# A change to a kernel

A Trainium2 kernel in raw Bass. Each change is traced through the code before it is run; then its result is given, and at the end why.

## The kernel

This version passes the check below. Parts that the changes do not touch are left out, as marked.

~~~python
from contextlib import ExitStack
import concourse.bass as bass
from concourse import mybir
P = 128
F32 = mybir.dt.float32
F32R = mybir.dt.float32r
I32 = mybir.dt.int32
ALU = mybir.AluOpType
ACT = mybir.ActivationFunctionType
AX = mybir.AxisListType
NEG = -1.0e30
LN_EPS = 1e-5
L2_EPS2 = 1e-24
HEADS, DH = 8, 64
QK_SCALE = 8.0
FMAX_DMA = 16
def wait(eng, semaphore, value):
    if isinstance(value, int) and value <= 0:
        return
    eng.wait_ge(semaphore, value)
def wait_apart(eng, passed, *waits):
    for semaphore, value in waits:
        wait(eng, semaphore, value)
    eng.sem_inc(passed, 1)
def build(nc, x, ctx_in, mask, g_xattn, g_ffn, Wq, bq, Wk, bk, Wv, bv, ln_gamma, ln_beta,
          wqkv, q_scale, k_scale, wo, ln_g, ln_b, w1, b1, w2, b2, rot_tab, win_mask, ident_in, shift_in, out):
    NB, S, D = x.shape
    T = S // P
    KC = D // P
    DEPTH = wqkv.shape[0]
    INNER = HEADS * DH
    PAIRS = HEADS // 2
    HID = w2.shape[1]
    HC = (HID + P - 1) // P
    HT = HID - (HC - 1) * P
    hrows = [P] * (HC - 1) + [HT]
    HF = HID - HT
    GT = P // 2
    W1C = 2 * HF + GT + HT
    STEPS = DEPTH * NB
    XSCALE = float(D) ** -0.5
    YTC = S + 3
    NS, SB = 4, 3
    assert S == 2 * P and D == 2 * P and DEPTH == 2
    xmid = nc.dram_tensor("xmid", [NB, P, T * D], F32, kind="Internal").ap()
    ystream = nc.dram_tensor("ystream", [STEPS, P, T * D], F32, kind="Internal").ap()
    st = ExitStack()
    with st:
        def sb(name, shape, dt=F32):
            return st.enter_context(nc.sbuf_tensor(name, shape, dt))
        def sem(name):
            return st.enter_context(nc.semaphore(name))
# ... lines 53 to 55 left out
        w2_hl = [sb(f"w2_{n}", [P, HC, D], F32R) for n in ("hi", "lo")]
# ... lines 57 to 73 left out
        XTILES = 17
# ... lines 75 to 112 left out
        hrs = sb("hrs", [P, T])
        hmr = sb("hmr", [P, T])
        table_touch = sb("table_touch", [P, 2])
        hn = sb("hn", [P, T, D])
        hT = [sb(f"hT_{n}", [P, KC, S], F32R) for n in ("hi", "lo")]
        gl = sb("gl", [P, 2, S])
        u_pair = sb("u_pair", [P, 2, S])
        hn_flat = hn[:].rearrange("p t d -> p (t d)")
        u_full = [u_pair[:, 0, :], u_pair[:, 1, :], hn_flat[:, 0:S], hn_flat[:, S:2 * S]]
        u = [sb(f"u_{n}", [P, HC, S], F32R) for n in ("hi", "lo")]
        ps = st.enter_context(nc.psum_tensor("ps", [P, 8, 512], F32))
        def bank(i):
            return ps[:, i, :]
        def halves(i):
            return ps[:, i, :].rearrange("p (t n) -> p t n", t=2)
        ident_loaded, wx_in, cst_in, rot_in, cst2_in, wa_in, wb_in = (
            sem(n) for n in ("ident_loaded", "wx_in", "cst_in", "rot_in", "cst2_in", "wa_in", "wb_in"))
        w_high, w_ready, w2_ready = sem("w_high"), sem("w_ready"), sem("w2_ready")
        b1_mm, b1_done, w1_scaled = sem("b1_mm"), sem("b1_done"), sem("w1_scaled")
        zeros_set, nhalf_set, tanh_done, prep_done = sem("zeros_set"), sem("nhalf_set"), sem("tanh_done"), sem("prep_done")
        touch_set, q1_done, u_last = sem("touch_set"), sem("q1_done"), sem("u_last")
        dve_passed, pool_passed = sem("dve_passed"), sem("pool_passed")
        x_loaded, c_loaded, m_loaded, xres_loaded = (
            sem(n) for n in ("x_loaded", "c_loaded", "m_loaded", "xres_loaded"))
        xmid_stored, y_stored = sem("xmid_stored"), sem("y_stored")
        stats, var, eps_add, rstd_done = (
            [sem(f"{n}_{k}") for k in ("x", "ctx", "mid")] for n in ("stats", "var", "eps", "rstd"))
        (xn_done, c_tr, xn_tr, cT_done, xnT_done, k_mm, q_mm, v_mm, kT_x, qT_x,
         v_x, s_mm, mb_done, smax, nbx, exp_x, rlx, p_tr, pT_x, ctx_mm, xc_done, tn_done, tg_done,
         xmid_done, xrb_done, y_done_x) = (sem(n) for n in (
             "xn_done", "c_tr", "xn_tr", "cT_done", "xnT_done", "k_mm", "q_mm",
             "v_mm", "kT_x", "qT_x", "v_x", "s_mm", "mb_done", "smax", "nbx", "exp_x", "rlx", "p_tr",
             "pT_x", "ctx_mm", "xc_done", "tn_done", "tg_done", "xmid_done", "xrb_done", "y_done_x"))
        ynext_in, yres_in, xm_in, res_stored = (
            sem(n) for n in ("ynext_in", "yres_in", "xm_in", "res_stored"))
        (y_tr, sh_mm, yT_high, yT_done, qk_mm, v_mm2, sq_done, ss_done, ssc_done, rn_done, rot_done, sum_done, ksum_done,
         ks_done, v_done, o_high, hT_high, u_raw, u_high, qk_tr, q_done, k_done, s_mm2, mn_done, e_done, rl_done,
# ... lines 150 to 158 left out
        def rows(ap):
            return ap.rearrange("(t p) d -> p t d", p=P)
        def flat(t):
            return t[:].rearrange("p t d -> p (t d)")
        def run_x(eng, turn, between=lambda b: None):
            turn(0, True, False, False, True)
            between(1)
# ... lines 166 to 176 left out
        VPIECES = FIRST + PIECES - LAST_W2
        def raws(l):
            if l == 0:
                return [turned[:].rearrange("p (k n) -> p k n", k=KC), kT[:], w1_raw, w2_raw]
            return [wqkv_raw, wo_raw, w1_raw, w2_raw]
        def pieces(l, first):
            full = raws(l)
            found = []
# ... lines 185 to 195 left out
        def run_steps(eng, step):
            step(0, 0, None)
            step(1, 0, 0)
            with eng.Fori(2, NB) as s:
                step(s, 0, 0)
            step(NB, 1, 0)
            with eng.Fori(NB + 1, STEPS - 1) as s:
                step(s, 1, 1)
            step(STEPS - 1, 1, 1)
            step(STEPS, None, 1)
        @block.sync
        def _(sp):
            def load_x(b):
                sp.dma_start(x_in, rows(x[b])).then_inc(x_loaded, 16)
            def load_c(b):
                sp.dma_start(c_in, rows(ctx_in[b])).then_inc(c_loaded, 16)
            def load_m(b):
                sp.dma_start(m_in, rows(mask[b])).then_inc(m_loaded, 16)
# ... lines 214 to 245 left out
            def load_layer(l, part):
# ... lines 247 to 251 left out
                else:
# ... lines 253 to 255 left out
                    sp.dma_start(w2_to[:, 0:HC - 1, :],
                                 w2[l, 0:HID - HT, :].rearrange("(c p) n -> p c n", p=P)).then_inc(wb_in, 16)
                    sp.dma_start(w2_to[0:HT, HC - 1, :], w2[l, HID - HT:HID, :]).then_inc(wb_in, 16)
            def load_constants(which):
                for dst, src in which:
                    sp.dma_start(dst, src, allow_slow_non_contiguous=True).then_inc(cst2_in, 16)
            def turn(b, project, weigh, finish, ahead):
                if isinstance(b, int) and b == NB + 1:
                    load_constants(small[12:][12:])
                if ahead:
                    sp.wait_ge(xn_done, T * (b + 1))
                    load_x(b + 1)
                if isinstance(b, int) and b == NB - 1:
                    first_input()
                if finish:
                    wait(sp, xmid_done, b - 2)
                    sp.dma_start(x_res, rows(x[b - 2])).then_inc(xres_loaded, 16)
                if ahead:
                    sp.wait_ge(c_tr, b + 1)
                    load_c(b + 1)
                if finish:
                    sp.wait_ge(xmid_done, b - 1)
                    sp.dma_start(xmid[b - 2], arena[:, 15, :]).then_inc(xmid_stored, 16)
                    sp.wait_ge(y_done_x, T * (b - 1))
                    sp.dma_start(ystream[b - 2], arena[:, 16, :]).then_inc(y_stored, 16)
                if ahead:
                    sp.wait_ge(mb_done, b + 1)
                    load_m(b + 1)
                if isinstance(b, int) and b < 2:
                    load_layer(0, b)
                if isinstance(b, int) and b == 1:
                    for dst, src in small[7:12]:
                        sp.dma_start(dst, src, allow_slow_non_contiguous=True).then_inc(rot_in, 16)
                if isinstance(b, int) and NB - 1 <= b <= NB:
                    n = 6 * (b - NB + 1)
                    load_constants(small[12:][n:n + 6])
            def first_input():
                sp.wait_ge(y_stored, 16)
                sp.dma_start(flat(y_next), ystream[0]).then_inc(ynext_in, 16)
            run_x(sp, turn)
            sp.wait_ge(y_stored, 16 * NB)
            sp.wait_ge(xmid_stored, 16 * NB)
            def step(s, la, lf):
                f = s - 1
                if isinstance(s, int) and s == 0:
# ... lines 301 to 326 left out
        def _(pe):
            mm = nc.tensor.matmul
            def transpose_rows(src, b):
                for k in range(KC):
                    for t in range(T):
                        last = nc.tensor.transpose(bank(b)[:, k * S + t * P:k * S + t * P + P],
                                                   src[:, t, k * P:(k + 1) * P], ident[:])
                return last
            def split_product(out, lhsT, rhs, start, stop):
                for i, (a, b) in enumerate(((0, 0), (0, 1), (1, 0))):
                    last = mm(out, lhsT(a), rhs(b), start=(start and i == 0), stop=(stop and i == 2))
                return last
            pe.wait_ge(ident_loaded, 16)
            def project_T(w, src, b, done):
                for m in range(KC):
                    for k in range(KC):
                        last = mm(bank(b)[:, m * S:(m + 1) * S], w[:, k, m * P:(m + 1) * P],
                                  src[:, k, :], start=(k == 0), stop=(k == KC - 1))
                last.then_inc(done, 1)
            def score(b):
                pe.wait_ge(kT_x, KC * (b + 1))
                pe.wait_ge(qT_x, KC * (b + 1))
                wait(pe, smax, T * b)
                for qt in range(T):
                    for k in range(KC):
                        last = mm(bank(5)[:, qt * S:(qt + 1) * S], xqT[:, k, qt * P:(qt + 1) * P],
                                  xkT[:, k, :], start=(k == 0), stop=(k == KC - 1))
                last.then_inc(s_mm, 1)
            def transpose_probs(b):
                pe.wait_ge(exp_x, T * (b + 1))
                wait(pe, pT_x, b)
                for kt in range(T):
                    for qt in range(T):
                        last = nc.tensor.transpose(bank(6)[:, kt * S + qt * P:kt * S + qt * P + P],
                                                   xp[:, qt, kt * P:(kt + 1) * P], ident[:])
                last.then_inc(p_tr, 1)
            def weigh_values(b):
                pe.wait_ge(pT_x, b + 1)
                pe.wait_ge(v_x, b + 1)
                wait(pe, xc_done, T * b)
                for qt in range(T):
                    for kt in range(T):
                        last = mm(bank(7)[:, qt * D:(qt + 1) * D], xpT[:, kt, qt * P:(qt + 1) * P],
                                  xv[:, kt, :], start=(kt == 0), stop=(kt == T - 1))
                last.then_inc(ctx_mm, 1)
            def turn(b, project, weigh, finish, ahead):
                if not project:
                    return
                if project:
                    pe.wait_ge(c_loaded, 16 * (b + 1))
                    wait(pe, cT_done, b)
                    transpose_rows(c_in, 0).then_inc(c_tr, 1)
                    pe.wait_ge(xn_done, T * (b + 1))
                    wait(pe, xnT_done, b)
                    transpose_rows(xn, 1).then_inc(xn_tr, 1)
                if weigh:
                    score(b - 1)
                if project:
                    if isinstance(b, int) and b == 0:
                        pe.wait_ge(wx_in, 48)
                    pe.wait_ge(cT_done, b + 1)
                    wait(pe, kT_x, KC * b)
                    project_T(wk_sb, cT, 2, k_mm)
                    wait(pe, v_x, b)
                    for t in range(T):
                        for k in range(KC):
                            last = mm(bank(4)[:, t * D:(t + 1) * D], cT[:, k, t * P:(t + 1) * P],
                                      wv_sb[:, k, :], start=(k == 0), stop=(k == KC - 1))
                    last.then_inc(v_mm, 1)
                if weigh:
                    transpose_probs(b - 1)
                if project:
                    pe.wait_ge(xnT_done, b + 1)
                    wait(pe, qT_x, KC * b)
                    project_T(wq_sb, xnT, 3, q_mm)
                if weigh:
                    weigh_values(b - 1)
# ... lines 404 to 408 left out
            def up_parts(c):
                if c < HC - 1:
                    return [(c * P, P, 0), (HF + c * P, P, 1)]
                return [(2 * HF, GT + HT, 0)]
            def bias_products(l):
                pe.wait_ge(wb_in, 16 * WB_PARTS * (l + 1))
                pe.wait_ge(mn_done, T * (HEADS * NB * l + HEADS - 2))
                for c in range(HC):
                    for o, r, n in up_parts(c):
                        for k in range(KC):
                            last = mm(ps[0:r, 2, n * HC + c:n * HC + c + 1],
                                      w1_raw[:, k, o:o + r], lgb[:, l, 1, k:k + 1],
                                      start=(k == 0), stop=(k == KC - 1))
                last.then_inc(b1_mm, 1)
            def step(s, la, lf):
                f = s - 1
                def project(t, parts):
# ... lines 426 to 435 left out
                    for j in parts:
                        if j == 2:
                            if t == 0:
                                wait(pe, x1_done, s)
                            else:
                                wait(pe, o_done, PAIRS * s)
                        if t == 0 and isinstance(s, int) and s in (0, NB):
                            pe.wait_ge(w_ready, VPIECES * la + j + 1)
                        o = bank(i + j) if j < 2 else bank(2 + 4 * t)
                        for k in range(KC):
                            c0 = k * YTC - k + t * P
                            last = split_product(o, lambda a: yT[a][:, c0:c0 + P],
                                                 lambda a: wqkv_hl[a][:, k, j * INNER:(j + 1) * INNER],
                                                 k == 0, k == KC - 1)
                        last.then_inc((qk_mm, qk_mm, v_mm2)[j], 1)
                def up(c):
                    i = 5 + c % 2
                    if c == 0:
                        pe.wait_ge(hT_done, s)
                        if lf == 1 or (isinstance(s, int) and s == 1):
                            pe.wait_ge(w_ready, VPIECES * (lf + 1))
                            pe.wait_ge(w2_ready, 2 * (lf + 1))
                    if c < 2:
                        pe.wait_ge(o_done, PAIRS * s)
                        if c == 1 and la is not None:
                            pe.wait_ge(v_done, T * (s + 1))
                    else:
                        pe.wait_ge(u_raw, HC * f + c - 1)
                    for o, r, n in up_parts(c):
                        for k in range(KC):
                            last = split_product(ps[0:r, i, n * S:(n + 1) * S],
                                                 lambda a: w1_hl[a][:, k, o:o + r], lambda a: hT[a][:, k, :],
                                                 k == 0, k == KC - 1)
                    last.then_inc(up_mm, 1)
                def tr_heads(t, j):
                    i = 0 if t == 0 else 3
                    if j == 0:
                        pe.wait_ge(sq_done, 2 * (T * s + t + 1))
                    if j == 0:
                        pe.wait_ge(ks_done, T * s + t + 1)
                    for c in range(PAIRS):
                        last = nc.tensor.transpose(bank(i + j)[:, c * P:(c + 1) * P],
                                                   t1[:, t, j * INNER + c * P:j * INNER + (c + 1) * P],
                                                   ident[:])
                    last.then_inc(qk_tr, 1)
                def scores_own(pair):
                    for h in (2 * pair, 2 * pair + 1):
                        if h >= SB:
                            pe.wait_ge(mn_done, T * (HEADS * s + h - SB + 1))
                    for h in (2 * pair, 2 * pair + 1):
                        r = slice(h % 2 * DH, h % 2 * DH + DH)
                        mm(bank(h % SB)[:, 0:P], qT[r, pair, 0:P], kT[r, pair, 0:P], start=True, stop=True)
                def scores_both(pair):
                    for h in (2 * pair, 2 * pair + 1):
                        r = slice(h % 2 * DH, h % 2 * DH + DH)
                        mm(bank(h % SB)[:, P:3 * P], qT[r, pair, P:S], kT[r, pair, :], start=True, stop=True)\
                            .then_inc(s_mm2, 1)
                def tr_probs(h):
                    b, p = bank(3 + h % 2), pr[:, h % NS, :]
                    pe.wait_ge(pn_done, T * (HEADS * s + h + 1))
                    if h >= 2:
                        pe.wait_ge(pT_done, HEADS * s + h - 1)
                    nc.tensor.transpose(b[:, 0:P], p[:, 2 * P:3 * P], ident[:])
                    nc.tensor.transpose(b[:, P:2 * P], p[:, 0:P], ident[:])
                    nc.tensor.transpose(b[:, 2 * P:3 * P], p[:, P:2 * P], ident[:]).then_inc(pt_tr, 1)
                def weighted(pair):
                    b = bank(5 + pair % 2)
                    pe.wait_ge(pT_done, HEADS * s + 2 * pair + 2)
                    if pair >= 2:
                        pe.wait_ge(o_done, PAIRS * s + pair - 1)
                    elif lf is not None:
                        pe.wait_ge(u_done, HC * s)
                    for j in range(2):
                        h = 2 * pair + j
                        mm(b[j * DH:(j + 1) * DH, 0:S], vs[:, 0, h * DH:(h + 1) * DH], pT[:, h % 4, P:3 * P],
                           start=True, stop=False)
                    for j in range(2):
                        h = 2 * pair + j
                        mm(b[j * DH:(j + 1) * DH, P:S], vs[:, 1, h * DH:(h + 1) * DH], pT[:, h % 4, 0:P],
                           start=False, stop=True).then_inc(pv_mm, 1)
                def down(n):
                    t, c = n // HC, n % HC
                    if t == 0:
                        pe.wait_ge(u_done, HC * f + c + 1)
                    last = split_product(bank(7)[:, t * D:(t + 1) * D], lambda a: u[a][:, c, t * P:(t + 1) * P],
                                         lambda a: w2_hl[a][:, c, :], c == 0, c == HC - 1)
                    if n == T * HC - 1:
                        last.then_inc(dn_mm, 1)
                def shift_rows():
                    pe.wait_ge(x1_done, s)
                    wait(pe, res_done, f)
                    o = bank(7)[:, 0:T * P].rearrange("p (t n) -> p t n", t=T)
                    mm(o[:, 0, :], shift[:, 0:P], x1[:, 0, P:D], start=True, stop=True)
                    mm(o[:, 1, :], shift[:, 0:P], x1[:, 1, P:D], start=True, stop=False)
                    mm(o[:, 1, :], shift[:, P:2 * P], x1[:, 0, P:D], start=False, stop=True).then_inc(sh_mm, 1)
                A, F = la is not None, lf is not None
                first = isinstance(s, int) and s == 0
                if first:
                    score(NB - 1)
                if A:
                    project(0, (0,))
                if F:
                    shift_rows()
                if A:
# ... lines 540 to 570 left out
                def downs(upto):
                    nonlocal n
                    while F and n < upto:
                        down(n)
                        n += 1
# ... lines 576 to 605 left out
                if A:
# ... lines 607 to 610 left out
                    for t in range(T):
                        for c in range(PAIRS):
                            last = split_product(bank(2)[:, t * D:(t + 1) * D],
                                                 lambda a: oT[a][:, c, t * P:(t + 1) * P],
                                                 lambda a: wo_hl[a][:, c, :], c == 0, c == PAIRS - 1)
                    last.then_inc(wo_mm, 1)
            run_steps(pe, step)
        @block.scalar
        def _(act):
            A = nc.scalar.activation
            def high_parts(l, first, which=slice(None)):
                act.wait_ge(wa_in if first else wb_in, 16 * (2 if first else WB_PARTS) * (l + 1))
                if l:
                    act.wait_ge(wo_mm if first else dn_mm, NB)
                for i, (full, high, low) in list(enumerate(pieces(l, first)))[which]:
                    if not first and i >= LAST_W2 - FIRST:
                        act.wait_ge(w1_scaled, KC * l + i + 1 - (LAST_W2 - FIRST))
                    A(high, full, ACT.Copy).then_inc(w_high, 1)
            def turn(b, project, weigh, finish, ahead):
                def projected(i):
                    mm_done, done, dst, j = ((k_mm, kT_x, xkT, 1), (q_mm, qT_x, xqT, 0))[i]
                    act.wait_ge(mm_done, b + 1)
                    wait(act, s_mm, b)
                    if isinstance(b, int) and b == 0:
                        act.wait_ge(cst_in, 16 * 7)
                    for m in range(KC):
                        A(dst[:, m, :], halves(2 + i)[:, m, :], ACT.Identity,
                          bias=bqk[:, j, m:m + 1]).then_inc(done, 1)
                if project:
                    act.wait_ge(c_tr, b + 1)
                    wait(act, v_mm, b)
                    A(cT, halves(0), ACT.Copy).then_inc(cT_done, 1)
                    act.wait_ge(xn_tr, b + 1)
                    wait(act, q_mm, b)
                    A(xnT, halves(1), ACT.Copy).then_inc(xnT_done, 1)
                last_projection = isinstance(b, int) and b == NB - 1
                if last_projection:
                    high_parts(0, True, slice(0, 2))
                if weigh:
                    act.wait_ge(nbx, b)
                    wait(act, rlx, b - 1)
                    wait(act, p_tr, b - 1)
                    for t in range(T):
                        A(xp[:, t, :], xs[:, t, :], ACT.Exp, bias=xnb[:, t:t + 1], scale=XSCALE,
                          accum_out=xl[:, t:t + 1]).then_inc(exp_x, 1)
                if project:
                    projected(0)
                if weigh:
                    act.wait_ge(p_tr, b)
                    wait(act, ctx_mm, b - 1)
                    A(xpT, halves(6), ACT.Copy).then_inc(pT_x, 1)
                if last_projection:
                    high_parts(0, True, slice(2, 3))
                if project:
                    projected(1)
                if last_projection:
                    high_parts(0, True, slice(3, 4))
            def evac_yT(n):
                act.wait_ge(y_tr, n)
                dst = yT[0][:].rearrange("p (k c) -> p k c", c=YTC)[:, :, 0:S]
                A(dst, halves(0), ACT.Copy).then_inc(yT_high, 1)
            def between(b):
                if b == 1:
                    A(tg[:], g_in[:], ACT.Tanh).then_inc(tanh_done, 1)
                    act.wait_ge(touch_set, 1)
                if b == NB:
                    act.wait_ge(zeros_set, ZEROS)
                    evac_yT(1)
            run_x(act, turn, between)
            def step(s, la, lf):
                f = s - 1
                def squares(t, j):
                    act.wait_ge(qk_mm, 2 * (T * s + t) + j + 1)
                    wait(act, ss_done, 2 * (T * s + t) + j - 1)
                    i = 0 if t == 0 else 3
                    A(sqb[:, j * INNER:(j + 1) * INNER], bank(i + j), ACT.Square).then_inc(sq_done, 1)
                def values(t):
                    act.wait_ge(v_mm2, T * s + t + 1)
                    wait(act, pv_mm, HEADS * s)
                    A(vs[:, t, :], bank(2 + 4 * t), ACT.Copy).then_inc(v_done, 1)
                def gelu(c):
                    act.wait_ge(up_mm, HC * f + c + 1)
                    wait(act, u_raw, HC * f + max(0, c - 1))
                    r = hrows[c]
                    if c < HC - 1:
                        A(gl[:, c % 2, :], ps[:, 5 + c % 2, S:2 * S], ACT.Gelu,
                          bias=b1_sb[:, lf, 1, c:c + 1]).then_inc(gl_done, 1)
                    else:
                        A(gl[0:r, c % 2, :], ps[GT:GT + r, 5 + c % 2, 0:S], ACT.Gelu,
                          bias=b1_sb[GT:GT + r, lf, 1, c:c + 1]).then_inc(gl_done, 1)
                def high_u(c):
                    act.wait_ge(u_raw, HC * f + c + 1)
                    r = hrows[c]
                    A(u[0][0:r, c, :], u_full[c % 4][0:r, :], ACT.Copy).then_inc(u_high, 1)
                def queries_T():
                    act.wait_ge(qk_tr, 2 * T * s + 1)
                    wait(act, s_mm2, HEADS * s)
                    A(qT[:, :, 0:P], bank(0).rearrange("p (c n) -> p c n", c=PAIRS), ACT.Copy).then_inc(q_done, 1)
                def keys_T(t):
                    i = 0 if t == 0 else 3
                    act.wait_ge(qk_tr, 2 * (T * s + t) + 2)
                    A(kT[:, :, t * P:(t + 1) * P], bank(i + 1).rearrange("p (c n) -> p c n", c=PAIRS),
                      ACT.Copy).then_inc(k_done, 1)
                def exps(h):
                    act.wait_ge(mn_done, T * (HEADS * s + h + 1))
                    if h >= NS:
                        act.wait_ge(pt_tr, HEADS * s + h - NS + 1)
                    wait(act, rl_done, HEADS * s)
                    for t, (a, b) in enumerate(((0, P), (P, 3 * P))):
                        A(pr[:, h % NS, a:b], sm[:, h % NS, a:b], ACT.Exp, bias=mn[:, h, t:t + 1],
                          scale=-1.0, accum_out=ls[:, h, t:t + 1]).then_inc(e_done, 1)
                def probs_T(h):
                    act.wait_ge(pt_tr, HEADS * s + h + 1)
                    wait(act, pv_mm, HEADS * s + (h - 2 if h % 2 == 0 else h - 3) if h >= 4 else HEADS * s)
                    A(pT[:, h % 4, :], bank(3 + h % 2)[:, 0:3 * P], ACT.Copy).then_inc(pT_done, 1)
                def heads_out(pair):
                    act.wait_ge(pv_mm, HEADS * s + 2 * pair + 2)
                    wait(act, wo_mm, s)
                    A(oT[0][:, pair, :], bank(5 + pair % 2)[:, 0:S], ACT.Copy).then_inc(o_high, 1)
                if isinstance(s, int) and s == NB:
                    high_parts(1, True)
                def normalise_rows():
                    act.wait_ge(sh_mm, s)
                    act.wait_ge(hshift_done, s)
                    wait(act, h_tr, f)
                    wait(act, u_done, HC * f)
                    for t in range(T):
                        for i, half in enumerate((x1[:, t, 0:P], bank(7)[:, t * P:(t + 1) * P])):
                            last = A(hn[:, t, i * P:(i + 1) * P], half, ACT.Identity,
                                     bias=hmr[:, t:t + 1], scale=hrs[:, t:t + 1])
                    last.then_inc(hn_done, 1)
                if la is not None:
                    squares(0, 0)
# ... lines 744 to 750 left out
                if lf is not None:
                    act.wait_ge(h_tr, s)
                    wait(act, up_mm, HC * f)
                    A(hT[0][:], halves(7), ACT.Copy).then_inc(hT_high, 1)
                    A(table_touch[:, 1:2], table_touch[:, 0:1], ACT.Gelu)
                if la is not None:
# ... lines 757 to 795 left out
        def _(dve):
            V = nc.vector
            V.memset(nhalf[:], -0.5).then_inc(nhalf_set, 1)
            V.memset(table_touch[:], 0.0).then_inc(touch_set, 1)
            def statistics(kind, n, values):
                for t in range(T):
                    V.bn_stats(xst[:, kind, t, :], values[:, t, :]).then_inc(stats[kind], 1)
                for t in range(T):
                    wait_apart(dve, dve_passed, (stats[kind], T * n + t + 1))
                    V.bn_aggr(xmv[:, kind, t, :], xst[:, kind, t, :]).then_inc(var[kind], 1)
            def normalised(kind, n, dst, src, done):
                dve.wait_ge(rstd_done[kind], n + 1)
                for t in range(T):
                    V.tensor_scalar(dst[:, t, :], src[:, t, :], xmv[:, kind, t, 0:1], xrs[:, kind, t:t + 1],
                                    ALU.subtract, ALU.mult).then_inc(done, 1)
            def context(b):
                dve.wait_ge(ctx_mm, b + 1)
                dve.wait_ge(rlx, b + 1)
                wait(dve, tg_done, b)
                for t in range(T):
                    V.tensor_scalar(xc[:, t, :], halves(7)[:, t, :], xrl[:, t:t + 1], None,
                                    ALU.mult).then_inc(xc_done, 1)
                dve.wait_ge(xc_done, T * (b + 1))
                statistics(1, b, xc)
            def gate_context(b):
                normalised(1, b, xc, xc, tn_done)
                dve.wait_ge(tn_done, T * (b + 1))
                V.tensor_tensor(xc, xc, gam_bc[:].unsqueeze(1).to_broadcast([P, T, D]),
                                ALU.mult).then_inc(tg_done, 1)
            def add_context(b):
                dve.wait_ge(tg_done, b + 1)
                dve.wait_ge(xrb_done, b + 1)
                wait(dve, xmid_stored, 16 * b)
                V.tensor_tensor(x_mid, xc, x_res, ALU.add).then_inc(xmid_done, 1)
                dve.wait_ge(xmid_done, b + 1)
                statistics(2, b, x_mid)
            def normalise_mid(b):
                wait(dve, y_stored, 16 * b)
                normalised(2, b, y_new, x_mid, y_done_x)
            def turn(b, project, weigh, finish, ahead):
                if not weigh and finish:
                    return
                if finish:
                    context(b - 2)
                if weigh:
                    dve.wait_ge(v_mm, b)
                    V.tensor_tensor(xv, halves(4), bv_bc[:].unsqueeze(1).to_broadcast([P, T, D]),
                                    ALU.add).then_inc(v_x, 1)
                if weigh:
                    wait_apart(dve, dve_passed, (s_mm, b), (mb_done, b),
                               (exp_x, T * (b - 1)))
                    for t in range(T):
                        V.tensor_tensor_reduce(xs[:, t, :], halves(5)[:, t, :], mbias[:, t, :], 1.0, NEG,
                                               ALU.add, ALU.max, xmx[:, t:t + 1]).then_inc(smax, 1)
                    dve.wait_ge(smax, T * b)
                    V.tensor_scalar(xnb[:], xmx[:], -XSCALE, None, ALU.mult).then_inc(nbx, 1)
                if finish:
                    gate_context(b - 2)
                if project:
                    dve.wait_ge(m_loaded, 16 * (b + 1))
                    wait(dve, smax, T * b)
                    V.tensor_scalar(mbias, m_in, 0, NEG, ALU.is_equal, ALU.mult).then_inc(mb_done, 1)
                if finish:
                    add_context(b - 2)
                if weigh:
                    dve.wait_ge(exp_x, T * b)
                    wait(dve, xc_done, T * (b - 1))
                    V.reciprocal(xrl[:], xl[:]).then_inc(rlx, 1)
                if ahead:
                    dve.wait_ge(x_loaded, 16 * (b + 2))
                    statistics(0, b + 1, x_in)
                if isinstance(b, int) and b == NB:
                    low_parts(0, True, slice(2, FIRST))
                if finish:
                    normalise_mid(b - 2)
                if ahead:
                    dve.wait_ge(xn_tr, b + 1)
                    normalised(0, b + 1, xn, x_in, xn_done)
            def low_parts(l, first, which=slice(None)):
                for i, (full, high, low) in list(enumerate(pieces(l, first)))[which]:
                    dve.wait_ge(w_high, PIECES * l + (0 if first else FIRST) + i + 1)
                    V.tensor_tensor(low, full, high.bitcast(F32), ALU.subtract).then_inc(w_ready, 1)
            def fold_offset(l):
                dve.wait_ge(b1_mm, l + 1)
                sums = ps[:, 2, 0:2 * HC].rearrange("p (h c) -> p h c", h=2)
                V.tensor_tensor(b1_sb[:, l, :, 0:HC - 1], b1_sb[:, l, :, 0:HC - 1], sums[:, :, 0:HC - 1],
                                ALU.add).then_inc(b1_done, 1)
                for half, q in enumerate((0, GT)):
                    b = b1_sb[q:q + HT, l, half, HC - 1:HC]
                    V.tensor_tensor(b, b, sums[q:q + HT, 0, HC - 1:HC], ALU.add).then_inc(b1_done, 1)
            def low_yT(n):
                dve.wait_ge(yT_high, n)
                hi, lo = (p[:].rearrange("p (k c) -> p k c", c=YTC)[:, :, 0:S] for p in yT)
                V.tensor_tensor(lo, halves(0), hi.bitcast(F32), ALU.subtract).then_inc(yT_done, 1)
            def between(b):
                if b == 2:
                    dve.wait_ge(tanh_done, 1)
                    V.tensor_scalar(gam_bc[:], gam_bc[:], tg[:, 0:1], None, ALU.mult).then_inc(prep_done, 1)
                    V.tensor_scalar(bet_bc[:], bet_bc[:], tg[:, 0:1], None, ALU.mult).then_inc(prep_done, 1)
                    dve.wait_ge(prep_done, 2)
                if b == NB:
                    low_parts(0, True, slice(0, 2))
                    dve.wait_ge(zeros_set, ZEROS)
                    low_yT(1)
# ... lines 900 to 904 left out
            H = DH // 2
            dve.wait_ge(prep_done, 2 + 3 * DEPTH)
            def step(s, la, lf):
                f = s - 1
                def norms(t, j):
                    dve.wait_ge(sq_done, 2 * (T * s + t) + j + 1)
                    wait(dve, rn_done, T * (s - 1) + t + 1 if not isinstance(s, int) or s else 0)
                    V.tensor_reduce(ss[:, t, j * HEADS:(j + 1) * HEADS],
                                    sqb[:, j * INNER:(j + 1) * INNER].rearrange("p (h d) -> p h d", d=DH),
                                    AX.X, ALU.add).then_inc(ss_done, 1)
                def turned_parts(t):
                    i = 0 if t == 0 else 3
                    qk = ps[:, i:i + 2, :].rearrange("p a (h d) -> p a h d", d=DH)
                    return (qk, *(b.rearrange("p (a h d) -> p a h d", a=2, d=DH) for b in (t1[:, t, :], t2)))
                def rotate_cos(t):
                    wait(dve, qk_tr, 2 * (T * (s - 1) + t + 1) if not isinstance(s, int) or s else 0)
                    qk, a1, _ = turned_parts(t)
                    tc = tc_sb[la][:, t].unsqueeze(2).to_broadcast([P, 2, HEADS, DH])
                    V.tensor_tensor(a1, qk, tc, ALU.mult)
                def rotate_sin(t):
                    wait(dve, sum_done, T * s + t)
                    wait(dve, ksum_done, s + t)
                    qk, _, a2 = turned_parts(t)
                    ts = ts_sb[la][:, t].unsqueeze(2).to_broadcast([P, 2, HEADS, DH])
                    V.tensor_tensor(a2[:, :, :, 0:H], qk[:, :, :, H:DH], ts[:, :, :, 0:H], ALU.mult)
                    V.tensor_tensor(a2[:, :, :, H:DH], qk[:, :, :, 0:H], ts[:, :, :, H:DH], ALU.mult)\
                        .then_inc(rot_done, 1)
                def add_queries(t):
                    dve.wait_ge(rot_done, T * s + t + 1)
                    V.tensor_tensor(t1[:, t, 0:INNER], t1[:, t, 0:INNER], t2[:, 0:INNER],
                                    ALU.add).then_inc(sum_done, 1)
                def add_both(t):
                    dve.wait_ge(rot_done, T * s + t + 1)
                    V.tensor_tensor(t1[:, t, :], t1[:, t, :], t2, ALU.add).then_inc(sum_done, 1)
                def scale_heads(t):
                    dve.wait_ge(sum_done, T * s + t + 1)
                    if t == 0:
                        dve.wait_ge(ksum_done, s + 1)
                    dve.wait_ge(rn_done, T * s + t + 1)
                    heads = t1[:, t, :].rearrange("p (h d) -> p h d", d=DH)
                    by = rn[:, t, :].unsqueeze(2).to_broadcast([P, 2 * HEADS, DH])
                    V.tensor_tensor(heads, heads, by, ALU.mult).then_inc(ks_done, 1)
                def low_hT():
                    dve.wait_ge(hT_high, s)
                    V.tensor_tensor(hT[1][:], halves(7), hT[0][:].bitcast(F32), ALU.subtract).then_inc(hT_done, 1)
                def gated(c):
                    dve.wait_ge(gl_done, HC * f + c + 1)
                    wait(dve, dn_mm, f)
                    if c >= 4:
                        dve.wait_ge(u_done, HC * f + c - 3)
                    r = hrows[c]
                    V.scalar_tensor_tensor(u_full[c % 4][0:r, :], ps[0:r, 5 + c % 2, 0:S],
                                           b1_sb[0:r, lf, 0, c:c + 1], gl[0:r, c % 2, :],
                                           ALU.add, ALU.mult).then_inc(u_raw, 1)
                def high_last_u():
                    c, r = HC - 1, hrows[HC - 1]
                    dve.wait_ge(u_raw, HC * s)
                    V.tensor_copy(u[0][0:r, c, :], u_full[c % 4][0:r, :]).then_inc(u_last, 1)
                def low_oT(pair):
                    dve.wait_ge(o_high, PAIRS * s + pair + 1)
                    V.tensor_tensor(oT[1][:, pair, :], bank(5 + pair % 2)[:, 0:S],
                                    oT[0][:, pair, :].bitcast(F32), ALU.subtract).then_inc(o_done, 1)
                def row_min(h):
                    wait_apart(dve, dve_passed, (s_mm2, HEADS * s + h + 1),
                               (e_done, T * (HEADS * s + max(0, h - NS + 1))))
                    for t, (a, b) in enumerate(((0, P), (P, 3 * P))):
                        V.tensor_tensor_reduce(sm[:, h % NS, a:b], bank(h % SB)[:, a:b], wmask[:, a:b], 1.0,
                                               -NEG, ALU.add, ALU.min, mn[:, h, t:t + 1]).then_inc(mn_done, 1)
                def row_sum(h):
                    dve.wait_ge(e_done, T * (HEADS * s + h + 1))
                    wait(dve, pn_done, T * HEADS * s)
                    V.reciprocal(rl[:, h, :], ls[:, h, :]).then_inc(rl_done, 1)
                A, F = la is not None, lf is not None
                def shifted_halves(t):
                    return (x1[:, t, 0:P], bank(7)[:, t * P:(t + 1) * P])
                def row_statistics():
                    dve.wait_ge(sh_mm, s)
                    for t in range(T):
                        for i, half in enumerate(shifted_halves(t)):
                            V.bn_stats(hst[:, t, i, :], half).then_inc(hbn_a, 1)
                    wait(dve, heps, f)
                    wait(dve, hneg_done, f)
                    for t in range(T):
                        wait_apart(dve, dve_passed, (hbn_a, 2 * (T * f + t + 1)))
                        V.bn_aggr(hmv[:, t, :], hst[:, t, :, :]).then_inc(hbn, 1)
                def queries_T():
                    dve.wait_ge(qk_tr, 2 * (T * s + 1) + 1)
                    wait(dve, s_mm2, HEADS * s)
                    V.tensor_copy(qT[:, :, P:S], bank(3).rearrange("p (c n) -> p c n", c=PAIRS)).then_inc(q1_done, 1)
                start = isinstance(s, int) and s == 0
                if isinstance(s, int) and s == NB:
# ... lines 996 to 1061 left out
                if F:
                    dve.wait_ge(dn_mm, s)
                    dve.wait_ge(xb_done, s)
                    wait(dve, res_stored, 16 * f)
                    V.tensor_tensor(yo, halves(7), x1b, ALU.add).then_inc(yo_done if lf else res_done, 1)
                    if lf == 1:
                        dve.wait_ge(yo_done, s - NB)
# ... lines 1069 to 1082 left out
        def _(pool):
            G = nc.gpsimd
            pool.wait_ge(nhalf_set, 1)
            def rstd(var, dst, a, b, after_a):
                G.tensor_scalar(dst, var, LN_EPS, 1.0, ALU.add, ALU.mult).then_inc(a, 1)
                pool.wait_ge(a, after_a)
                G.tensor_tensor(dst, dst, nhalf[:, 0:T], ALU.pow).then_inc(b, 1)
            def rstd_x(kind, n):
                wait_apart(pool, pool_passed, (var[kind], T * (n + 1)))
                rstd(xmv[:, kind, :, 1], xrs[:, kind, :], eps_add[kind], rstd_done[kind], n + 1)
            def context_rstd(b):
                rstd_x(1, b)
                pool.wait_ge(xres_loaded, 16 * (b + 1))
                G.tensor_tensor(x_res, x_res, bet_bc[:].unsqueeze(1).to_broadcast([P, T, D]),
                                ALU.add).then_inc(xrb_done, 1)
            def turn(b, project, weigh, finish, ahead):
                if not weigh and finish:
                    return
                if finish:
                    context_rstd(b - 2)
                    rstd_x(2, b - 2)
                if ahead:
                    rstd_x(0, b + 1)
            def between(b):
                if b == 2:
                    for part in (*yT, *u):
                        G.memset(part[:].bitcast(F32), 0.0).then_inc(zeros_set, 1)
                    for part in w2_hl:
                        G.memset(part[:, HC - 1, :].bitcast(F32), 0.0).then_inc(zeros_set, 1)
                    pool.wait_ge(prep_done, 2)
                if b == NB:
                    pool.wait_ge(rot_in, 16 * 5)
                    H = DH // 2
                    for l in range(DEPTH):
# ... lines 1117 to 1124 left out
            run_x(pool, turn, between)
            def step(s, la, lf):
                f = s - 1
                def inverse_norms(t):
                    wait_apart(pool, pool_passed, (ss_done, 2 * (T * s + t + 1)))
                    G.tensor_scalar(ss[:, t, :], ss[:, t, :], L2_EPS2, 1.0, ALU.max, ALU.mult)\
                        .then_inc(ssc_done, 1)
                    pool.wait_ge(ssc_done, T * s + t + 1)
                    wait(pool, ks_done, T * s)
                    G.tensor_tensor(rn[:, t, :], ss[:, t, :], nhalf[:], ALU.pow).then_inc(rn_done, 1)
                def add_keys(t):
                    pool.wait_ge(rot_done, T * s + t + 1)
                    G.tensor_tensor(t1[:, t, INNER:2 * INNER], t1[:, t, INNER:2 * INNER], t2[:, INNER:2 * INNER],
                                    ALU.add).then_inc(ksum_done, 1)
                def low_u(c):
                    if c < HC - 1:
                        pool.wait_ge(u_high, (HC - 1) * f + c + 1)
                    else:
                        pool.wait_ge(u_last, s)
                    r = hrows[c]
                    G.tensor_tensor(u[1][0:r, c, :], u_full[c % 4][0:r, :], u[0][0:r, c, :].bitcast(F32),
                                    ALU.subtract).then_inc(u_done, 1)
                def scale_w1(l):
                    wait_apart(pool, pool_passed, (b1_mm, l + 1))
                    for k in range(KC):
                        G.tensor_scalar(w1_raw[:, k, :], w1_raw[:, k, :], lgb[:, l, 0, k:k + 1], 1.0,
                                        ALU.mult, ALU.mult).then_inc(w1_scaled, 1)
                def low_w2(l):
                    for i, (full, high, low) in enumerate(pieces(l, False)[0:LAST_W2 - FIRST]):
                        pool.wait_ge(w_high, PIECES * l + FIRST + i + 1)
                        G.tensor_tensor(low, full, high.bitcast(F32), ALU.subtract).then_inc(w2_ready, 1)
                def normalise(h):
                    wait_apart(pool, pool_passed, (rl_done, HEADS * s + h + 1))
                    for t, (a, b) in enumerate(((0, P), (P, 3 * P))):
                        G.tensor_scalar(pr[:, h % NS, a:b], pr[:, h % NS, a:b], rl[:, h, t:t + 1], 1.0,
                                        ALU.mult, ALU.mult).then_inc(pn_done, 1)
                if lf is not None:
                    wait_apart(pool, pool_passed, (hbn, T * s),
                                                (hn_done, f))
                    rstd(hmv[:, :, 1], hrs[:], heps, hrstd, s)
                    G.tensor_scalar(hmr[:], hmv[:, :, 0], -1.0, 1.0, ALU.mult, ALU.mult).then_inc(hneg_done, 1)
                    pool.wait_ge(hrstd, s)
                    pool.wait_ge(hneg_done, s)
                    G.tensor_tensor(hmr[:], hmr[:], hrs[:], ALU.mult).then_inc(hshift_done, 1)
                start = isinstance(s, int) and s == 0
                if la is not None:
                    inverse_norms(0)
                    add_keys(0)
                    inverse_norms(1)
                if start:
                    context_rstd(NB - 1)
                    rstd_x(2, NB - 1)
                def add_offset():
                    pool.wait_ge(x1_done, s)
                    wait(pool, res_done, f)
                    G.tensor_tensor(x1b, x1[:], b2_bc[lf][:].unsqueeze(1).to_broadcast([P, T, D]),
                                    ALU.add).then_inc(xb_done, 1)
                if lf is not None:
                    for c in range(HC):
                        low_u(c)
                    if la is None:
                        add_offset()
                if la is not None:
                    for h in range(HEADS):
                        normalise(h)
                        if lf is not None and h == HEADS // 2:
                            add_offset()
                if isinstance(s, int) and s in (0, NB):
                    scale_w1(la)
                    low_w2(la)
            run_steps(pool, step)
CONSTS = 16 * 16
WB_PARTS = 6
ZEROS = 6
def host_tables(S):
    import numpy as np
    half = np.arange(0, DH, 2, dtype=np.float32)
    inv = (np.float32(1.0) / np.float32(10000.0) ** (half / np.float32(DH))).astype(np.float32)
    t = np.arange(S, dtype=np.float32)
# ... lines 1204 to 1208 left out
    def both(a, b):
        return np.concatenate([a, b], axis=1)
# ... lines 1211 to 1219 left out
_INS = ['x', 'ctx_1024', 'mask_BxSxS2_ik1', 'g_xattn', 'g_ffn', 'L0_xattn_Wq', 'L0_xattn_bq', 'L0_xattn_Wk',
# ... lines 1221 to 1223 left out
def kernel(**inputs):
# ... lines 1225 to 1229 left out
    arrays.update(rot_tab=tab, win_mask=win, identity=eye, row_shift=down)
    nc = bacc.Bacc("TRN2", target_bir_lowering=False, num_devices=1, dynamic_dma_scratch_size=8192)
    args = [nc.dram_tensor(n, a.shape, mybir.dt.from_np(a.dtype), kind="ExternalInput").ap()
            for n, a in arrays.items()]
    out = nc.dram_tensor("out", arrays['x'].shape, F32, kind="ExternalOutput").ap()
# ... lines 1235 to 1238 left out
~~~

## The check

Each version is built for the chip and then run in the instruction-level simulator with its race detector on. The run must end, and the outputs must be finite and agree with the reference within bounds. A version can fail by a data race, a semaphore race, a deadlock, NaN or inf, wrong values, a read of memory that it has not written, or a refusal by the build. The simulator fills memory that was never written with NaN and refuses most reads of bytes that still belong to an earlier tile.

## Change 1, to the kernel above

~~~diff
--- before.py
+++ after.py
@@ -128,6 +128,7 @@
         ident_loaded, wx_in, cst_in, rot_in, cst2_in, wa_in, wb_in = (
             sem(n) for n in ("ident_loaded", "wx_in", "cst_in", "rot_in", "cst2_in", "wa_in", "wb_in"))
         w_high, w_ready, w2_ready = sem("w_high"), sem("w_ready"), sem("w2_ready")
+        w2_copied = sem("w2_copied")
         b1_mm, b1_done, w1_scaled = sem("b1_mm"), sem("b1_done"), sem("w1_scaled")
         zeros_set, nhalf_set, tanh_done, prep_done = sem("zeros_set"), sem("nhalf_set"), sem("tanh_done"), sem("prep_done")
         touch_set, q1_done, u_last = sem("touch_set"), sem("q1_done"), sem("u_last")
@@ -455,6 +456,7 @@
                         if lf == 1 or (isinstance(s, int) and s == 1):
                             pe.wait_ge(w_ready, VPIECES * (lf + 1))
                             pe.wait_ge(w2_ready, 2 * (lf + 1))
+                            pe.wait_ge(w2_copied, lf + 1)
                     if c < 2:
                         pe.wait_ge(o_done, PAIRS * s)
                         if c == 1 and la is not None:
@@ -517,8 +519,13 @@
                     t, c = n // HC, n % HC
                     if t == 0:
                         pe.wait_ge(u_done, HC * f + c + 1)
-                    last = split_product(bank(7)[:, t * D:(t + 1) * D], lambda a: u[a][:, c, t * P:(t + 1) * P],
-                                         lambda a: w2_hl[a][:, c, :], c == 0, c == HC - 1)
+                    o = bank(7)[:, t * D:(t + 1) * D]
+                    if c < HC - 1:
+                        last = split_product(o, lambda a: u[a][:, c, t * P:(t + 1) * P],
+                                             lambda a: w2_hl[a][:, c, :], c == 0, False)
+                    else:
+                        for a in range(2):
+                            last = mm(o, u[0][:, c, t * P:(t + 1) * P], w2_hl[a][:, c, :], start=False, stop=(a == 1))
                     if n == T * HC - 1:
                         last.then_inc(dn_mm, 1)
                 def shift_rows():
@@ -626,6 +633,8 @@
                     if not first and i >= LAST_W2 - FIRST:
                         act.wait_ge(w1_scaled, KC * l + i + 1 - (LAST_W2 - FIRST))
                     A(high, full, ACT.Copy).then_inc(w_high, 1)
+                    if not first and i == 1:
+                        A(w2_hl[0][GT:GT + HT, HC - 1, :], full, ACT.Copy).then_inc(w2_copied, 1)
             def turn(b, project, weigh, finish, ahead):
                 def projected(i):
                     mm_done, done, dst, j = ((k_mm, kT_x, xkT, 1), (q_mm, qT_x, xqT, 0))[i]
@@ -1140,9 +1149,11 @@
                     if c < HC - 1:
                         pool.wait_ge(u_high, (HC - 1) * f + c + 1)
                     else:
+                        wait_apart(pool, pool_passed, (u_done, HC * f + HC - 1))
                         pool.wait_ge(u_last, s)
                     r = hrows[c]
-                    G.tensor_tensor(u[1][0:r, c, :], u_full[c % 4][0:r, :], u[0][0:r, c, :].bitcast(F32),
+                    low = u[1][0:r, c, :] if c < HC - 1 else u[0][GT:GT + r, c, :]
+                    G.tensor_tensor(low, u_full[c % 4][0:r, :], u[0][0:r, c, :].bitcast(F32),
                                     ALU.subtract).then_inc(u_done, 1)
                 def scale_w1(l):
                     wait_apart(pool, pool_passed, (b1_mm, l + 1))
@@ -1182,6 +1193,7 @@
                 if lf is not None:
                     for c in range(HC):
                         low_u(c)
+                    wait_apart(pool, pool_passed, (u_done, HC * s))
                     if la is None:
                         add_offset()
                 if la is not None:
~~~

### Trace

1. The diff, hunk by hunk.
   - A new semaphore `w2_copied`.
   - PE `up(0)` gains `wait_ge(w2_copied, lf + 1)` in the guarded branch.
   - PE `down(n)`: the last chunk of bank 7 uses two products of `u[0]` with `w2_hl[0]` and `w2_hl[1]`, instead of three.
   - ACT `high_parts`: after piece i == 1 of the second group, a second copy of `full` goes to `w2_hl[0][GT:GT + HT, HC - 1, :]`.
   - Pool `low_u`: a `u_done` wait before the last chunk, whose output moves from `u[1][0:r]` to `u[0][GT:GT + r]`.
   - Pool step: a wait on `u_done >= HC * s` after the loop.

2. Sizes. HID is not printed, so take symbols: `hrows[HC-1] = HT`, GT = 64. `gelu` already reads `ps[GT:GT + r, ...]`, so 64 + HT fits in 128. The new rows start at 64 and rows 0:HT lie below them. Rows HT:64 and 64+HT:128 are between and above.

3. Do the two products give the same sum? Formerly the chunk gave uh·wh + uh·wl + ul·wh. Now `u[0]` holds uh in rows 0:HT and ul in rows 64:64+HT. `w2_hl[0]` holds wh in both ranges, so a = 0 gives uh·wh + ul·wh. With a = 1, `w2_hl[1]` holds wl in rows 0:HT. Its rows 64 and up must be zero, or ul meets something foreign. They come from `G.memset(part[:, HC - 1, :].bitcast(F32), 0.0)` for both parts. Low products are written by `low_w2` into `low`, whose slice is in `pieces`, partly left out. In the passing code the last chunk contracted all 128 rows, but then `u` rows 64 and up were zero, so the old result alone does not prove the rows of `w2_hl[1]` zero. What supports it is the load, which fills only `w2_to[0:HT, HC - 1, :]`, and the existence of the memset for the rest. A `low` covering more rows would have read raw rows that the load does not fill.

4. Which piece is i == 1? `low_w2` runs over `pieces(l, False)[0:LAST_W2 - FIRST]`, and PE waits for `w2_ready` at 2 per layer, so there are two w2 pieces. From i = 2 on, `high_parts` waits `w1_scaled` at KC*l + i - 1. The load makes one DMA for chunks 0 to HC-2 and one for the tail. That i == 1 is the tail and not the body is in the left-out lines of `pieces`. With the body, [P, HC-1, D] would not fit the [HT, D] output. The printed lines give no sign of that order.

5. Zeros in the remaining rows. `for part in (*yT, *u)` clears all of `u[0]`, so rows HT:64 and 64+HT:128 are finite. `high_last_u` writes only 0:HT and the new Pool output only 64:64+HT. No NaN enters the 128-row contraction. `low_u` no longer writes `u[1][:, HC-1]`, and the new branch does not read it.

6. Accumulation flags. For t = 0, c = 0 the first product has start True (c == 0 and i == 0). Chunks up to HC-2 pass stop False. The last chunk has start False twice, and stop at a == 1. The same for t = 1 in columns D:2D. Where start falls has not changed: t = 1 starts after t = 0 is complete, and nothing later adds to t = 0. `last` at n = T*HC-1 is the a == 1 product, so `dn_mm` still rises once per step.

7. Does PE see ul before reading? At t = 0, c = HC-1 it waits `u_done >= HC*f + HC`. For s = 1, f = 0 that is HC: HC increments of Pool, one per `low_u`, the last carried by the write to `u[0][64:]`. Pool also waited `u_last >= s` first, so DVE's rows are ordered through Pool. At t = 1 the same data is already covered.

8. Write after read on `u[0][64:]`. At s = 2, Pool writes after `u_last >= 2`. DVE reaches that after `gated`, which has `wait(dve, dn_mm, f)` with f = 1, the completed downs of step 1. So the overwrite follows the earlier PE reads, in the middle steps and at s = STEPS alike. The initial memset is ordered too: DVE waited `zeros_set >= ZEROS` before any `u_last`.

9. Could the new Pool waits hang? Before the last chunk at s = 1: HC*0 + HC-1 increments, exactly the ones issued by c = 0..HC-2. In the middle, HC*f are older and HC-1 are new. After the loop: HC*f + HC = HC*s. Each only waits for Pool's own earlier instructions, whose inputs come from ACT, DVE and PE work that does not need Pool's later `add_offset` or `normalise` before it in this step. Is the latter true? `u_raw` for c >= 4 needs `u_done` HC*f + c-3, low chunks; `low_u(HC-1)` already waited for `u_last`, which needs the last `u_raw`. So the added wait asks for nothing further upstream.

10. Operand legality. Pool's inputs both start at partition 0 and its output at 64, a quadrant start. The Trainium skill's page on the GPSIMD engine says that core k works on its own 16 partitions, and does not state that an output may start elsewhere. It states no rule that refuses it either, so this remains a residual risk. Its warning that consecutive Pool instructions are no barrier between cores applies if a later Pool instruction reads the new rows. None does: the next step's `low_u(HC-1)` reads rows 0:HT only. For ACT, `gelu` already reads at 64 and writes at 0, and the copy makes the opposite shift. Output dtype is F32R in both, as for the old destinations.

11. The `w2_copied` chain. ACT increments once for l = 0 and once for l = 1. PE at s = 1 asks for 1, and for s >= NB+1 asks for 2. ACT's writes for l = 1 follow `act.wait_ge(dn_mm, NB)`, the last down of layer 0, so they cannot overtake reads of the old weights. For l = 0 ACT waited `zeros_set` in `between(NB)`, so the copy follows the memset.

12. Who overwrites `full` while the second copy reads it? The next w2 load is in `load_layer`, whose waits are left out. If it waited only on `w2_ready`, `low_w2` could pass on a `w_high` raised before the copy. If it waits for the w1 pieces first, those `w_high` increments come later on ACT, whose queue is strict FIFO according to the Trainium skill's page on PSUM. The printed lines do not show a race here; the load order (w2 DMAs after other `wb_in` parts) leans to safety. The `while` loop for downs and the place of `low_w2` at step end are unchanged.

13. Weighing. The arithmetic, counts and zero rows close. The riskiest new access is Pool's write of `u[0][64:64+HT]`, closed for PE by `pe.wait_ge(u_done, HC * f + c + 1)` and against the old reads by `wait(dve, dn_mm, f)`. Left over are the raw-buffer reload behind `load_layer` and the shifted Pool output. The forecast is that the version passes.

Verdict before the run: it passes the check (chance of passing: 80 in 100).

### Result

The version passed the check. It also gave the right result on a Trainium2 chip.

## Why change 1 passed

A near version failed with a data race:

~~~text
RaceCondition: Serialization hazard (Pool instruction with Q7 core 4 writing SBUF partitions 64-79 then Pool instruction with Q7 core 0 writing SBUF partitions 64-79): the earlier instruction is Pool instruction #112 and engine Pool is only synchronized with Pool instructions through #109 when the current instruction issues; two Q7 cores both reading, or both writing, the same 16 SBUF partitions at the same time can corrupt data and hang the Pool engine (seen on trn2 hardware). Make the Pool engine wait for the earlier instruction's completion before it issues the current one.
Earlier instruction:
[cut]
~~~

From that version to this one:

~~~diff
--- before.py
+++ after.py
@@ -1150,4 +1150,5 @@
                         pool.wait_ge(u_high, (HC - 1) * f + c + 1)
                     else:
+                        wait_apart(pool, pool_passed, (u_done, HC * f + HC - 1))
                         pool.wait_ge(u_last, s)
                     r = hrows[c]
@@ -1193,4 +1194,5 @@
                     for c in range(HC):
                         low_u(c)
+                    wait_apart(pool, pool_passed, (u_done, HC * s))
                     if la is None:
                         add_offset()
~~~

The risk lies in moving the Pool output of the last chunk to `u[0][GT:GT + r, c, :]`, which starts at partition 64. Pool's Q7 cores are counted from an operand's start partition. Core 0 therefore writes partitions 64-79 there, while in the full chunks, whose output is `u[1][0:r, c, :]` with r = P, core 4 writes those partitions. The bytes differ, but the partitions are the same.

The message states the deciding rule: two Q7 cores both writing the same 16 partitions at the same time can corrupt data and hang Pool, so Pool must wait for the earlier instruction's completion. The GPSIMD page supports the premise that consecutive Pool instructions are not a barrier between cores.

The near version lacked both added waits. Its message names core 4, then core 0 on partitions 64-79. Among the printed Pool instructions only the shifted `low_u` output starts at partition 64, so it is the later one. The earlier one (#112) fits the full chunk just before it. `wait_apart(pool, pool_passed, (u_done, HC * f + HC - 1))` closes that pair: it counts every earlier full chunk. The existing `pool.wait_ge(u_last, s)` orders DVE's write. Through the `u_done` wait in `gated` for the last chunk, it also covers Pool's chunks up to `c = HC - 5`, but not the last three full ones. That agrees with a message that has Pool synchronized through #109 and not with #112.

`wait_apart(pool, pool_passed, (u_done, HC * s))` guards the reverse order, the shifted write before later Pool work starting at partition 0. Leaving out only that wait is not run. Before the change every `low_u` output started at partition 0, so equal cores met equal partitions.

The trace in hindsight. The forecast was right, but the trace did not reach what the new Pool waits are for. Step 9 tested them only for a hang. Step 10 is false where it says the warning "applies if a later Pool instruction reads the new rows": by the message, two cores writing the same 16 partitions also need a wait, even for different bytes, and full chunk and shifted chunk do that at 64-79. Step 13 picked the right access but closed it with PE's and DVE's waits, not with Pool's own. The result settles step 10's doubt about a shifted Pool output, and the simulator run found no race in step 12's reload of the raw w2 buffer. Steps 3 and 4 rested on the left-out `pieces`, step 12 on `load_layer`, and step 11 on an unseen `high_parts(0, False)` call.

To carry over. When a Pool operand moves to another start partition, recount which Q7 core touches each group of 16 partitions, and check that Pool waits for completion between it and neighbouring Pool instructions with another start, even where the bytes differ.
